# A change to a kernel

A Trainium2 kernel in raw Bass. Each change is traced through the code before it is run; then its result is given, and at the end why.

## The inputs

From the reference program:

~~~python
kernel_name = 'mk_perceiver_d1_seqx_r2_0f4abe'
~~~

The reference program's inputs, by name, type and shape:

~~~text
x: float32 [16, 64, 512]
ctx_1024: float32 [16, 512, 512]
L0_xattn_Wq: float32 [512, 512]
L0_xattn_bq: float32 [512]
L0_xattn_Wk: float32 [512, 512]
L0_xattn_bk: float32 [512]
L0_xattn_Wv: float32 [512, 512]
L0_xattn_bv: float32 [512]
L0_attn_x_proj_w: float32 [1024, 512]
L0_attn_dt_proj_w: float32 [1024, 512]
L0_attn_dt_proj_b: float32 [1024]
L0_attn_A_log: float32 [1024, 16]
L0_attn_D: float32 [1024]
L0_attn_B_proj_w: float32 [16, 512]
L0_attn_C_proj_w: float32 [16, 512]
L0_attn_conv_w: float32 [1024, 1, 4]
L0_attn_conv_b: float32 [1024]
L0_attn_out_proj_w: float32 [512, 1024]
L0_ffn_gate_weight: float32 [16, 512]
L0_ffn_e_bias: float32 [16]
L0_ffn_gate_proj: float32 [16, 256, 512]
L0_ffn_up_proj: float32 [16, 256, 512]
L0_ffn_down_proj: float32 [16, 512, 256]
~~~

## The kernel

This version passes the check below. Parts that the changes do not touch are left out, as marked.

~~~python
from contextlib import ExitStack
import concourse.bass as bass
from concourse import mybir
ALU = mybir.AluOpType
ACT = mybir.ActivationFunctionType
F32 = mybir.dt.float32
I32 = mybir.dt.int32
U32 = mybir.dt.uint32
AX_X = mybir.AxisListType.X
P = 128
D = 512
DC = D // P
T = 64
NB = 16
S_CTX = 512
KEYS = S_CTX // 2
KC = KEYS // P
G = 4
GB = NB // G
GT = GB * T
NT = GT // P
NU = 2 * GB
TI = T // 2
H = 8
DH = D // H
Q = H * TI
QB = Q // P
DI = 1024
NBK = DI // P
NS = 16
SW = NBK * GT
TAPS = 4
E = 16
TOPK = 4
# ... lines 35 to 41 stand in the diff
NUS = [2 * n for n in GBS]
# ... lines 43 to 49 stand in the diff
BLOCKS = [(TOPK * c + E * (P - 1)) // P for c in CAP]
# ... lines 51 to 58 stand in the diff
EPS = 1e-5
RESET = 1e30
C_BQ = 0
# ... lines 62 to 65 left out
C_D = C_CB + NBK
C_A = C_D + NBK
C_BK = C_A + NBK * NS
C_EB = C_BK + DC * H
C_T4 = C_EB + E
# ... lines 71 to 90 stand in the diff
            if k >= 1:
                out += [("wctx", UNIT0[g] + k - 1)] * 2
            if k == 1 and g >= 2:
                out += [("position", g - 2)]
                if g - 2 == WAVES[WAVE_OF[g - 2]][-1]:
# ... lines 96 to 103 left out
def perceiver_block(nc, x, ctx_t, ctx_n, wq_t, wk_w, wv_t, xp_t, dt_t, bc_t, ow_t, gate_t,
                    eg_t, eu_t, ed_t, params, bc_dram, out):
    with ExitStack() as es:
        def sb(name, cols, dtype=F32, stack=es):
            return stack.enter_context(nc.sbuf_tensor(name, [P, cols], dtype))
        def sem(name):
            return es.enter_context(nc.semaphore(name))
# ... lines 111 to 114 left out
        sb8 = [nrm_[0:H, 0:NUS[g] * Q].rearrange("p (u h i) -> p u h i", u=NUS[g], h=H) for g in range(NGR)]
        bcT = [nrm_[0:2 * NS, 0:GTS[g]] for g in range(NGR)]
        fx_ = sb("ffn_x", NT * D)
        fx = fx_[:, :].rearrange("p (n d) -> p n d", d=D)
        xT_ = sb("normed_t", DC * GT)
        xT = [xT_[:, 0:DC * GTS[g]].rearrange("p (c t) -> p c t", c=DC) for g in range(NGR)]
        ow_ = sb("out_w", NBK * D)
        ow = ow_[:, :].rearrange("p (k d) -> p k d", k=NBK)
        dA_ = sb("decay", 2 * SW)
# ... lines 124 to 130 stand in the diff
        bcs = [bcs_[:, s * 2 * GT:(s + 1) * 2 * GT] for s in range(2)]
        par = sb("params", C_END)
        gwt_ = sb("gate_weights", DC * E)
        gwt = gwt_[:, :].rearrange("p (c n) -> p c n", c=DC)
        ident = par[:, C_ID:C_ID + P]
# ... lines 136 to 188 left out
        w_dn = [v[:, 2 * DC * I:].rearrange("p (c d) -> p c d", c=IC) for v in wb_]
        xbT = [sb(f"block_x_t_{s}", D)[:, :].rearrange("p (c t) -> p c t", c=DC) for s in range(2)]
        route_ = sb("route_scratch", 4 * QB * KEYS)
# ... lines 192 to 205 stand in the diff
            return v[:, 1024:1024 + DC * GTS[c]].rearrange("p (c t) -> p c t", c=DC)
        xd = [nc.dram_tensor(f"dispatched_{w}", (ROWS[w], D), F32, kind="Internal").ap() for w in range(len(WAVES))]
        yd = [nc.dram_tensor(f"expert_out_{w}", (BLOCKS[w] * P, D), F32, kind="Internal").ap() for w in range(len(WAVES))]
        bank = [es.enter_context(nc.psum_tensor(f"bank{i}", [P, 512], F32)) for i in range(8)]
# ... lines 210 to 222 left out
        gu_in = [sem(f"gate_up_w_in{s}") for s in range(NW)]
        dn_in = [sem(f"down_w_in{s}") for s in range(NW)]
        xb_in = [sem(f"block_x_in{s}") for s in range(NX)]
        yb_out = [sem(f"block_y_out{s}") for s in range(NX)]
# ... lines 227 to 229 left out
        bc_out = sem("bc_written")
# ... lines 231 to 239 left out
        a_full = sem("bankA_full")
        a_free = sem("bankA_free")
        d_full = sem("bankD_full")
        d_free = sem("bankD_free")
        sb8_rdy = sem("qbk_ready")
        q_full = sem("ctx_queries_full")
        q_free = sem("ctx_queries_copied")
        s_full = sem("scores_full")
# ... lines 248 to 258 left out
        dl_rdy = sem("delta_ready")
        ys_rdy = sem("y_started")
        da_rdy = sem("decay_ready")
# ... lines 262 to 268 stand in the diff
        lg_rdy = sem("logits_ready")
        mask_rdy = sem("route_mask_ready")
        pos_rdy = sem("positions_ready")
# ... lines 272 to 276 left out
        xt_rdy = sem("block_x_t_ready")
# ... lines 278 to 281 left out
        y_rdy = sem("block_y_ready")
# ... lines 283 to 290 left out
        def _(sp):
            def load_ctx_t(n):
                if n < 2 * NB:
                    if n >= 2:
                        sp.wait_ge(s_full, n - 1)
# ... lines 296 to 311 left out
            def store_bc(g):
                sp.wait_ge(bc_rdy, g + 1)
                sp.dma_start(bc_of(g), bcT[g]).then_inc(bc_out, 16)
                sp.wait_ge(bc_out, 16 * (g + 1))
            def load_bc(k):
                if k >= 2:
                    sp.wait_ge(step_done, k - 1)
                g = k // NS
                src = bc_of(g).rearrange("(w s) t -> s w t", w=2)[k % NS]
                sp.dma_start(bcs[k % 2][:, 0:2 * GTS[g]].rearrange("p (w t) -> p w t", w=2),
                             src.unsqueeze(0).to_broadcast([P, 2, GTS[g]])).then_inc(bc_in[k % 2], 16)
# ... lines 323 to 325 left out
            def load_gate_up(w, j):
                q = BLOCK0[w] + j
                e = expert_of(w, j)
                if q >= NW:
                    sp.wait_ge(gu_full, q - NW + 1)
                for p, t in enumerate((eg_t, eu_t)):
                    sp.dma_start(wb_[q % NW][:, p * DC * I:(p + 1) * DC * I],
                                 t[bass.DynSlice(e, 1)].rearrange("o (p c) i -> p (o c i)", p=P)).then_inc(gu_in[q % NW], 16)
            def load_down(w, j):
                q = BLOCK0[w] + j
                e = expert_of(w, j)
                if q >= NW:
                    sp.wait_ge(y_full, q - NW + 1)
                sp.dma_start(wb_[q % NW][:, 2 * DC * I:],
                             ed_t[bass.DynSlice(e, 1)].rearrange("o (p c) d -> p (o c d)", p=P)).then_inc(dn_in[q % NW], 16)
# ... lines 341 to 353 left out
            def store_out(n, t):
                sp.wait_ge(comb_done, n + 1)
                sp.dma_start(out[t * P:(t + 1) * P], xs[:, t, :]).then_inc(out_done, 16)
            sp.dma_start(par[:, :], params).then_inc(par_in, 16)
            x_v = x.rearrange("(n p) d -> p n d", p=P)
            sp.dma_start(xs[:, 0:NTS[0], :], x_v[:, 0:NTS[0], :]).then_inc(x_in, 16)
            sp.dma_start(wq, wq_t.rearrange("(c p) e -> p c e", p=P)).then_inc(wq_in, 16)
            sp.dma_start(wkt, wk_w.rearrange("(c p) e -> p c e", p=P)).then_inc(wk_in, 16)
# ... lines 362 to 364 left out
            sp.dma_start(wv, wv_t.rearrange("(c p) e -> p c e", p=P)).then_inc(wv_in, 16)
            sp.dma_start(xs[:, NTS[0]:, :], x_v[:, NTS[0]:, :]).then_inc(xr_in, 16)
            sp.dma_start(bcw, bc_t.rearrange("(c p) e -> p c e", p=P)).then_inc(sw_in, 16)
            sp.dma_start(gwt, gate_t.rearrange("(c p) e -> p c e", p=P)).then_inc(sw_in, 16)
            sp.dma_start(ow, ow_t.rearrange("(k p) d -> p k d", p=P)).then_inc(ow_in, 16)
# ... lines 370 to 376 left out
            for g in range(NGR - 1):
                for s in range(LEAD):
                    load_bc(g * NS + s + 2)
                for k in range(NUS[g + 1]):
                    n = UNIT0[g + 1] + k + 1
                    load_ctx_t(n + 1)
# ... lines 383 to 402 stand in the diff
                    for j in range(NW):
                        load_gate_up(w, j)
                        load_down(w, j)
                    for j in range(NX):
                        load_block_x(w, j)
                for j in range(-2, n + 1):
                    if 0 <= j + 2 < n - NX:
                        load_block_x(w, j + 2 + NX)
                    if 0 <= j + 1 < n - NW:
                        load_gate_up(w, j + 1 + NW)
                    if 0 <= j - 1 < n - NW:
                        load_down(w, j - 1 + NW)
# ... lines 415 to 423 stand in the diff
                store_out(len(WTILES[0]) + i, t)
            sp.wait_ge(out_done, 16 * NTILES)
        @block.tensor
        def _(pe):
            ja, jd, norms = Count(), Count(), Count()
            ha = {}
            def job_a():
                if ja.n >= 2:
                    pe.wait_ge(a_free, ja.n - 1)
                ja.n += 1
                return bank[6 + (ja.n - 1) % 2]
            def job_d():
                if jd.n >= 2:
                    pe.wait_ge(d_free, jd.n - 1)
                jd.n += 1
                return bank[4 + (jd.n - 1) % 2]
            def transposes(src, n):
                per = 512 // (n * P)
                for c0 in range(0, DC, per):
# ... lines 443 to 447 left out
                    mm.then_inc(a_full, 1)
# ... lines 449 to 452 left out
            def ffn_logits(c):
# ... lines 454 to 463 left out
                mm.then_inc(a_full, 1)
            def positions(c):
# ... lines 466 to 471 left out
                for t in range(NTS[c]):
# ... lines 473 to 476 left out
                    mm = pe.matmul(o, tri_[:, :], at(TILE0[c] + t), start=not before, stop=True)
                mm.then_inc(a_full, 1)
                if c == WAVES[w][-1]:
                    b = job_a()
                    for v in WTILES[w]:
                        mm = pe.matmul(b[:, 0:E], ones8[:, :].to_broadcast([P, P]), at(v), start=(v == WTILES[w][0]), stop=(v == WTILES[w][-1]))
                    mm.then_inc(a_full, 1)
            def attn_prep(g):
                if g == 0:
                    pe.wait_ge(wq_in, 16)
                pe.wait_ge(a_free, ja.n)
                for m in range(DC):
                    b = job_a()
                    for c in range(DC):
                        mm = pe.matmul(b[:, 0:GTS[g]], wq[:, c, m * P:(m + 1) * P], xT[g][:, c, :],
# ... lines 492 to 502 stand in the diff
                    pe.wait_ge(wk_in, 16)
                gt = GTS[g]
                for c in range(DC):
                    for mp in range(DC // 2):
# ... lines 507 to 510 left out
                        for k in range(2):
                            m = 2 * mp + k
                            for hh in range(2):
                                r = slice(hh * DH, (hh + 1) * DH)
                                mm = pe.matmul(pair[hh][:, k * gt:(k + 1) * gt], wkt[r, m, c * P:(c + 1) * P],
                                               qT[g][r, m, :], start=True, stop=True)
                        mm.then_inc(q_full, 1)
                pe.wait_ge(q_free, (g + 1) * QPAIRS)
                pe.wait_ge(sb8_rdy, g + 1)
# ... lines 520 to 581 left out
            def projections(g):
# ... lines 583 to 585 left out
                pe.wait_ge(a_free, ja.n)
                b = job_a()
                for c in range(DC):
                    mm = pe.matmul(b[0:2 * NS, 0:gt], bcw[:, c, :], xT[g][:, c, :], start=(c == 0), stop=(c == DC - 1))
                mm.then_inc(a_full, 1)
                for w, landed in ((dtw, dtw_in), (xp, xpw_in)):
                    pe.wait_ge(landed, 16 * (g + 1))
                    for k in range(0, NBK, 2):
                        b = job_a()
                        for kk in range(2):
                            for c in range(DC):
                                mm = pe.matmul(b[:, kk * gt:(kk + 1) * gt], w[:, c, (k + kk) * P:(k + kk + 1) * P],
                                               xT[g][:, c, :], start=(c == 0), stop=(c == DC - 1))
                        mm.then_inc(a_full, 1)
            def out_proj(g):
                if g == 0:
                    pe.wait_ge(ow_in, 16)
                pe.wait_ge(step_done, NS * (g + 1))
                for t in range(NTS[g]):
                    b = job_d()
                    for k in range(NBK):
                        mm = pe.matmul(b[:, :], acc[g][:, k, t * P:(t + 1) * P], ow[:, k, :],
                                       start=(k == 0), stop=(k == NBK - 1))
# ... lines 609 to 619 stand in the diff
                pe.wait_ge(gu_in[q % NW], 32 * (q // NW + 1))
                if q >= 2:
                    pe.wait_ge(h_rdy, q - 1)
                o = bank[2 + q % 2][:, :].rearrange("p (g i) -> p g i", g=2)
                for c in range(DC):
                    mm = pe.matmul(o, xbT[q % 2][:, c, :], w_gu[q % NW][:, :, c, :], start=(c == 0), stop=(c == DC - 1))
                mm.then_inc(gu_full, 1)
            def hidden_t(q):
# ... lines 628 to 630 left out
                for c in range(IC):
                    mm = pe.transpose(b[:, c * P:(c + 1) * P], v[:, c, :], ident)
                mm.then_inc(a_full, 1)
                ha[q] = ja.n
# ... lines 635 to 649 stand in the diff
                    if 0 <= j + 1 < n:
                        gate_up(q0 + j + 1)
                    if 0 <= j - 1:
# ... lines 653 to 661 stand in the diff
            norm_transposes(0, NTS[0])
            attention(0)
            norm_transposes(0, NTS[0])
            projections(0)
            norm_transposes(NT, NTS[1])
            for g in range(NGR - 1):
                attention(g + 1)
                norm_transposes(0, NTS[g + 1])
# ... lines 670 to 678 stand in the diff
            experts(1)
        @block.scalar
        def _(act):
            ja, chain, norms = Count(), Count(), Count()
            def step(ins):
                chain.n += 1
                ins.then_inc(act_step, 1)
                act.wait_ge(act_step, chain.n)
            def job_a():
                ja.n += 1
                act.wait_ge(a_full, ja.n)
                return bank[6 + (ja.n - 1) % 2]
            def norm_std(n, var=mv_, std=rstd, first=0):
                norms.n += 1
                act.wait_ge(var_rdy, norms.n)
                v = var[:, :].rearrange("p (n k) -> p n k", k=2)
                act.activation(std[:, first:first + n], v[:, first:first + n, 1], ACT.Sqrt, bias=epsc[:, 0:1])\
                   .then_inc(std_rdy, 1)
            def norm_copy(dst, n):
                flat = dst.rearrange("p c t -> p (c t)")
                for c in range(n):
                    b = job_a()
                    ins = act.activation(flat[:, c * 512:(c + 1) * 512], b[:, :], ACT.Copy)
                    ins.then_inc(a_free, 1)
            def ffn_logits(c):
                n = NTS[c]
                norm_copy(ffn_xT(c), n)
                act.wait_ge(a_free, ja.n)
                act.nop().then_inc(fxt_rdy, 1)
# ... lines 708 to 710 left out
                act.activation(lgs[:, 0:n * E], b[:, 0:n * E], ACT.Exp, scale=-1.0).then_inc(a_free, 1)
                act.wait_ge(a_free, ja.n)
                act.nop().then_inc(lg_rdy, 1)
            def positions(c):
# ... lines 715 to 718 left out
                act.activation(pos[:, 0:n * E], b[:, 0:n * E], ACT.Copy).then_inc(a_free, 1)
                act.wait_ge(a_free, ja.n)
                act.nop().then_inc(pos_rdy, 1)
                if c == WAVES[WAVE_OF[c]][-1]:
# ... lines 723 to 725 left out
                    act.activation(cnt[:, :], b[:, 0:E], ACT.Copy).then_inc(a_free, 1)
                    act.wait_ge(a_free, ja.n)
                    act.nop().then_inc(cnt_rdy, 1)
            def attn_prep(g):
                for m in range(DC):
                    b = job_a()
# ... lines 732 to 737 stand in the diff
                if len(lead) > DC:
                    scan_decay(g - 1, lead.pop(0))
                for c in range(DC):
                    q = QT[g][:, :, c, :].rearrange("p u (mp k hh i) -> p mp hh k u i", mp=2, k=2, hh=2)
                    for mp in range(DC // 2):
                        n = g * QPAIRS + c * DC // 2 + mp
                        act.wait_ge(q_full, n + 1)
                        for hh in range(2):
                            ins = act.activation(q[:, mp, hh],
                                                 X[n % 2][hh][:, 0:2 * GTS[g]].rearrange("p (k u i) -> p k u i", k=2, u=NUS[g]),
                                                 ACT.Copy)
                        ins.then_inc(q_free, 1)
# ... lines 750 to 755 stand in the diff
                    act.wait_ge(t_full, n - 1)
                for qb in range(QB):
                    ins = act.activation(prob[n % 2][:, qb, :], bank[n % 2][:, qb * KEYS:(qb + 1) * KEYS], ACT.Exp,
                                         bias=nmax[:, n % 2 * QB + qb:n % 2 * QB + qb + 1],
                                         accum_out=rsum[:, n % 2 * QB + qb:n % 2 * QB + qb + 1])
                ins.then_inc(p_exp, 1)
            def normalise(n):
                act.wait_ge(sum_rdy, n + 1)
                for qb in range(QB):
                    ins = act.activation(prob[n % 2][:, qb, :], prob[n % 2][:, qb, :], ACT.Copy,
                                         scale=rsum[:, n % 2 * QB + qb:n % 2 * QB + qb + 1])
                ins.then_inc(p_nrm, 1)
            def keep_ctx(g, k):
                for half in range(2):
                    b = job_a()
                    act.activation(QT[g][:, k, 2 * half:2 * half + 2, :].rearrange("p c q -> p (c q)"), b[:, :], ACT.Copy)\
                       .then_inc(a_free, 1)
            def copy_probs(n):
                act.wait_ge(t_full, n + 1)
                if n >= 2:
                    act.wait_ge(a_full, CTX_DONE[n - 2])
# ... lines 777 to 789 left out
            def proj_dt(g, k0):
# ... lines 791 to 795 left out
                ins.then_inc(a_free, 1)
            def proj_x(g, k0):
# ... lines 798 to 804 left out
                for kk in range(2):
                    k = k0 + kk
                    w = C_CW + k * TAPS + TAPS - 1
                    ins = act.activation(u[g][:, k, :], b[:, kk * gt:(kk + 1) * gt], ACT.Identity,
                                         bias=par[:, C_CB + k:C_CB + k + 1], scale=par[:, w:w + 1])
                ins.then_inc(a_free, 1)
            def softplus_exp(g):
                act.wait_ge(a_free, CONV_JOBS[g])
                step(act.activation(sp_tmp[g], del_s[g], ACT.Abs))
                act.activation(sp_tmp[g], sp_tmp[g], ACT.Exp, scale=-1.0).then_inc(act_step, 1)
# ... lines 815 to 818 left out
            def silu(g):
                act.wait_ge(conv_done, (g + 1) * NBK // 2)
# ... lines 821 to 828 stand in the diff
                ins.then_inc(ys_rdy, 1)
                act.wait_ge(ys_rdy, g + 1)
            def scan_decay(g, j, first=0, end=NBK):
                n = g * NS + j
                gt = GTS[g]
                if j == 0 and first == 0:
                    act.wait_ge(dl_rdy, g + 1)
                if n >= 2 and first == 0:
                    act.wait_ge(scan_rd, n - 1)
                for k in range(first, end):
                    c = C_A + k * NS + j
                    ins = act.activation(dA[n % 2][:, k * gt:(k + 1) * gt], dlt[g][:, k, :], ACT.Exp,
                                         scale=par[:, c:c + 1])
                if end == NBK:
                    ins.then_inc(da_rdy, 1)
            def attention_units(g):
                for k in range(NUS[g]):
# ... lines 846 to 857 left out
                    if now:
                        scan_decay(g - 1, now[0], NBK // 2)
                    copy_probs(n)
                    for s in now[1:]:
# ... lines 862 to 868 stand in the diff
                for k in range(0, NBK, 2):
                    proj_dt(g, k)
                    if late:
                        scan_decay(g - 1, late.pop(0))
# ... lines 873 to 879 left out
                silu(g)
                if g + 1 < NGR:
# ... lines 882 to 888 stand in the diff
            def keep_y(q):
# ... lines 890 to 896 stand in the diff
            def experts(w):
                q0, n = BLOCK0[w], BLOCKS[w]
                for j in range(-2, n + 1):
# ... lines 900 to 902 left out
                        gate_tanh(q0 + j + 1)
                    if 0 <= j - 1:
# ... lines 905 to 920 stand in the diff
            norm_std(NTS[0], mv1_, rstd1)
            norm_copy(xT[0], NTS[0])
# ... lines 923 to 926 left out
            for g in range(NGR - 1):
                scan_decay(g, 0)
                scan_decay(g, 1)
                y_start(g)
                if g > 0:
# ... lines 932 to 944 stand in the diff
            positions(NGR - 1)
            experts(1)
        @block.vector
        def _(dve):
            jd, chain, norms, stats = Count(), Count(), Count(), Count()
            def step(ins):
                chain.n += 1
                ins.then_inc(dve_step, 1)
                dve.wait_ge(dve_step, chain.n)
            def job_d():
                jd.n += 1
                dve.wait_ge(d_full, jd.n)
                return bank[4 + (jd.n - 1) % 2]
            def norm_stats(tile0, n, var=mv_, std=rstd, first=0):
                for t in range(n):
                    step(dve.bn_stats(st_[:, 6 * t:6 * t + 6], xs[:, tile0 + t, :]))
                for t in range(n):
                    ins = dve.bn_aggr(var[:, 2 * (first + t):2 * (first + t) + 2], st_[:, 6 * t:6 * t + 6])
                stats.n += 1
                ins.then_inc(var_rdy, 1)
                dve.wait_ge(std_rdy, stats.n)
                step(dve.reciprocal(std[:, first:first + n], std[:, first:first + n]))
            def norm_apply(tile0, n, slot, var=mv_, std=rstd, first=0):
                for t in range(n):
                    q = first + t
                    ins = dve.tensor_scalar(nrm[:, slot + t, :], xs[:, tile0 + t, :], var[:, 2 * q:2 * q + 1],
                                            std[:, q:q + 1], ALU.subtract, ALU.mult)
                norms.n += 1
                ins.then_inc(nrm_rdy, 1)
# ... lines 974 to 977 left out
            def ffn_norm(c):
                norm_stats(TILE0[c], NTS[c])
# ... lines 980 to 999 stand in the diff
                                  bank[n % 2][:, :].rearrange("p (b k) -> p b k", b=QB), AX_X, ALU.max,
                                  negate=True).then_inc(nm_rdy, 1)
            def add_tiles(g):
                for t in range(NTS[g]):
                    b = job_d()
                    tile = xs[:, TILE0[g] + t, :]
                    dve.tensor_tensor(tile, tile, b[:, :], ALU.add).then_inc(d_free, 1)
                dve.wait_ge(d_free, jd.n)
            def conv_pads(g):
                for s in range(2):
                    ins = dve.memset(xi[g][s][:, :, 0:TAPS - 1], 0.0)
                ins.then_inc(pad_rdy, 1)
            def conv(g, k0):
                n = g * NBK // 2 + k0 // 2
                dve.wait_ge(a_free, CONV_JOBS[g] + k0 // 2 + 1)
                for q in range(TAPS - 1):
                    for kk in range(2):
# ... lines 1017 to 1020 left out
                        ins = dve.scalar_tensor_tensor(out=v, in0=src, scalar=w, in1=v, op0=ALU.mult, op1=ALU.add)
                    if q < TAPS - 2:
                        step(ins)
                ins.then_inc(conv_done, 1)
            def scan_inputs(g):
# ... lines 1026 to 1034 left out
                dve.memset(first, RESET).then_inc(dl_rdy, 1)
                dve.wait_ge(dl_rdy, g + 1)
# ... lines 1037 to 1040 left out
            def scan_step(g, j, parts=range(SCAN_PARTS)):
                n = g * NS + j
                gt = GTS[g]
                sw = NBK * gt
                h = hs_[:, 0:sw]
                h3 = h.rearrange("p (k t) -> p k t", k=NBK)
                bs, cs = (bcs[n % 2][:, w * gt:(w + 1) * gt].unsqueeze(1).to_broadcast([P, NBK, gt]) for w in range(2))
                if 0 in parts:
                    dve.wait_ge(bc_in[n % 2], 16 * (n // 2 + 1))
                    step(dve.tensor_tensor(h3, u[g], bs, ALU.mult))
                if 1 in parts:
                    dve.wait_ge(da_rdy, n + 1)
                    dve.tensor_tensor_scan(h, dA[n % 2][:, 0:sw], h, 0.0, ALU.mult, ALU.add).then_inc(scan_rd, 1)
                    dve.wait_ge(scan_rd, n + 1)
                if 2 in parts:
                    step(dve.tensor_tensor(h3, h3, cs, ALU.mult))
# ... lines 1057 to 1063 stand in the diff
                rk1, rk2 = (r[:, 0:nt * n * n] for r in route_buffers(c)[0:2])
                gt = rk1.rearrange("p (t i j) -> p t i j", t=nt, i=n)
                eq = rk2.rearrange("p (t i j) -> p t i j", t=nt, i=n)
                for t in range(nt):
# ... lines 1068 to 1070 left out
                    ins = dve.tensor_tensor(eq[:, t], other, mine, ALU.is_equal)
# ... lines 1072 to 1179 left out
            def hidden(q):
# ... lines 1181 to 1184 left out
                dve.tensor_tensor(o, o, b[:, I:2 * I], ALU.mult).then_inc(h_rdy, 1)
            def combine(n, t):
                dve.wait_ge(yg_in[n % 2], 16 * TOPK * (n // 2 + 1))
                tile = xs[:, t, :]
                for k in range(TOPK):
                    c = t * TOPK + k
                    ins = dve.scalar_tensor_tensor(out=tile, in0=yg_[n % 2][:, k, :], scalar=wk[:, c:c + 1], in1=tile,
# ... lines 1192 to 1194 left out
                ins.then_inc(comb_done, 1)
# ... lines 1196 to 1198 left out
            dve.memset(fx_[:, :], 0.0).then_inc(zero_rdy, 1)
            conv_pads(0)
            dve.wait_ge(par_in, 16)
            step(dve.tensor_scalar(par[:, C_BQ:C_BQ + DC], par[:, C_BQ:C_BQ + DC], DH ** -0.5, None, ALU.mult))
            step(dve.tensor_scalar(par[:, C_D:C_D + NBK], par[:, C_D:C_D + NBK], 0.5, None, ALU.mult))
            dve.wait_ge(aexp, 1)
            step(dve.tensor_scalar(par[:, C_A:C_A + NBK * NS], par[:, C_A:C_A + NBK * NS], -1.0, None, ALU.mult))
# ... lines 1206 to 1212 stand in the diff
                    norm_stats(NTS[0], NTILES - NTS[0], mv1_, rstd1, NTS[0])
                neg_max(k)
                invert_sums(k)
            add_tiles(0)
            dve.nop().then_inc(x1_rdy, 1)
# ... lines 1218 to 1222 left out
            scan_inputs(0)
            dve.wait_ge(cst_rdy, 1)
            step(dve.tensor_copy(iota[:, :], iota_i[:, :]))
# ... lines 1226 to 1233 stand in the diff
                        route(g - 1)
                for k in range(NUS[g + 1]):
                    n = UNIT0[g + 1] + k
# ... lines 1237 to 1245 left out
                    for s in now[1:]:
                        scan_step(g, s)
                    if k == 1 and g >= 1:
                        slots(g - 1)
# ... lines 1250 to 1257 stand in the diff
                conv_pads(g + 1)
# ... lines 1259 to 1285 stand in the diff
                    add_tiles(NGR - 1)
                    ffn_norm(NGR - 1)
                    route(NGR - 1)
# ... lines 1289 to 1294 left out
        def _(pool):
            pool.iota(iota_i[:, IO_B:IO_B + 1], [[1, 1]], base=0, channel_multiplier=1)
            pool.iota(iota_i[:, IO_J:IO_J + JMAX], [[P, JMAX]], base=0, channel_multiplier=0)
            for w in range(len(WAVES)):
                pool.iota(iota_i[:, IO_C + w * E:IO_C + (w + 1) * E], [[CAP[w], E]], base=0, channel_multiplier=0)
# ... lines 1300 to 1312 stand in the diff
                    for k in range(TOPK):
                        i = (TILE0[c] + t) * TOPK + k
                        pool.indirect_dma_start(xd[WAVE_OF[c]], bass.IndirectOffsetOnAxis(slot[:, i:i + 1].bitcast(U32), 0),
                                                fx[:, t, :], None).then_inc(dispatched, 16)
            def collect(n, w, t):
                if n >= 2:
                    pool.wait_ge(comb_done, n - 1)
                for k in range(TOPK):
                    i = t * TOPK + k
# ... lines 1322 to 1328 stand in the diff
                pool.wait_ge(yslot_rdy, w + 1)
                for s in range(NX):
                    pool.wait_ge(yb_out[s], 16 * len(range(s, end, NX)))
                for i, t in enumerate(WTILES[w]):
                    collect(w * len(WTILES[0]) + i, w, t)
def kernel(**inputs):
# ... lines 1335 to 1365 left out
    for name, v in data.items():
        v = np.ascontiguousarray(v)
        arrays[f"in_{name}"] = v
        args.append(nc.dram_tensor(f"in_{name}", v.shape, F32, kind="ExternalInput").ap())
    args.append(nc.dram_tensor("bc_scratch", (G, 2 * NS, GT), F32, kind="Internal").ap())
    args.append(nc.dram_tensor("out_0", (G * GT, D), F32, kind="ExternalOutput").ap())
# ... lines 1372 to 1374 left out
~~~

## The check

Each version is built for the chip and then run in the instruction-level simulator with its race detector on. The run must end, and the outputs must be finite and agree with the reference within bounds. A version can fail by a data race, a semaphore race, a deadlock, NaN or inf, wrong values, a read of memory that it has not written, or a refusal by the build. The simulator fills memory that was never written with NaN and refuses most reads of bytes that still belong to an earlier tile.

## Change 1, to the kernel above

~~~diff
--- before.py
+++ after.py
@@ -35,7 +35,7 @@
 I = 256
 IC = I // P
 NG = 4
-GBS = (4, 4, 4, 4)
+GBS = (2, 4, 4, 4, 2)
 NGR = len(GBS)
 GTS = [n * T for n in GBS]
 NTS = [n // P for n in GTS]
@@ -43,7 +43,7 @@
 TILE0 = [sum(NTS[:g]) for g in range(NGR)]
 UNIT0 = [sum(NUS[:g]) for g in range(NGR)]
 NTILES = sum(NTS)
-WAVES = ((0, 1), (2, 3))
+WAVES = ((0, 1, 2), (3, 4))
 WAVE_OF = [w for g in range(NGR) for w in range(len(WAVES)) if g in WAVES[w]]
 WTILES = [[TILE0[g] + t for g in gs for t in range(NTS[g])] for gs in WAVES]
 CAP = [P * len(t) for t in WTILES]
@@ -51,8 +51,7 @@
 BLOCK0 = [sum(BLOCKS[:w]) for w in range(len(WAVES))]
 ROWS = [E * c + b * P - TOPK * c for c, b in zip(CAP, BLOCKS)]
 CLEAR_ROWS = 512
-CLEARS = [(w, r, min(r + CLEAR_ROWS, ROWS[w])) for w in range(len(WAVES)) for r in range(0, ROWS[w], CLEAR_ROWS)]
-CLEAR_UNITS = range(8, 16)
+CLEAR_UNITS = [range(1, UNIT0[2]), range(UNIT0[2] + 2, UNIT0[3] + 2)]
 JMAX = max(CAP) // P
 NW = 3
 NX = 3
@@ -71,20 +70,36 @@
 C_T16 = C_T4 + NG * NG
 C_ID = C_T16 + E * E
 C_END = C_ID + P
-LEAD, TAIL, PRE = 4, 2, 2
+LEAD = 4
+UNIT_STATES = [NS - 8] * (NGR - 2) + [4]
+TAIL = [2] * (NGR - 2) + [1]
+PRE = [2] * (NGR - 2) + [1]
+LATE = LEAD + UNIT_STATES[-1] + TAIL[-1] + PRE[-1]
 LN_AFTER = 3
 SCAN_PARTS = 4
 STATS_UNIT = 3
 def unit_states(g, k):
-    n = NS - LEAD - TAIL - 2
+    n = UNIT_STATES[g]
     return list(range(LEAD + k * n // NUS[g + 1], LEAD + (k + 1) * n // NUS[g + 1]))
-def scan_parts(q):
-    return [(n // SCAN_PARTS, n % SCAN_PARTS) for n in range(SCAN_PARTS, NS * SCAN_PARTS)
-            if (n - SCAN_PARTS) * (BLOCKS[0] + 1) // ((NS - 1) * SCAN_PARTS) - 1 == q]
+def scan_work():
+    n0, n1 = (NGR - 2) * NS + LATE, NGR * NS
+    todo = [(n, p, GBS[n // NS] * (2 if p == 1 else 1)) for n in range(n0, n1) for p in range(SCAN_PARTS)]
+    total = sum(v for _, _, v in todo)
+    out = {j: [] for j in range(-1, BLOCKS[0])}
+    gone = 0
+    for n, p, v in todo:
+        out[gone * (BLOCKS[0] + 1) // total - 1].append((n, p))
+        gone += v
+    return out
+SCAN_WORK = scan_work()
+def step_of(n, part):
+    return next(j for j, v in SCAN_WORK.items() if (n, part) in v)
+OUT_STEP = step_of((NGR - 1) * NS - 1, SCAN_PARTS - 1) + 1
+ADD_STEP = OUT_STEP + 1
 def a_jobs():
     out = [("norm", 0)] * NTS[0]
     for g in range(NGR):
-        out += [("q", g)] * DC
+        out += [("q", g)] * DC + [("key_bias", g)]
         if g >= 2:
             out += [("ffn_norm", g - 2)] * NTS[g - 2] + [("logits", g - 2)]
         for k in range(NUS[g] + 1):
@@ -124,7 +139,6 @@
         dA = [dA_[:, s * SW:(s + 1) * SW] for s in range(2)]
         hs_ = sb("state", SW)
         acc_ = sb("y_acc", SW)
-        acc = [acc_[:, 0:NBK * GTS[g]].rearrange("p (k t) -> p k t", k=NBK) for g in range(NGR)]
         del_1 = sb("delta_odd", SW)
         u_1 = sb("u_odd", SW)
         bcs_ = sb("bc_bcast", 4 * GT)
@@ -192,14 +206,17 @@
         hid = [sb(f"hidden_{s}", I)[:, :] for s in range(2)]
         hidT = [sb(f"hidden_t_{s}", I)[:, :].rearrange("p (c t) -> p c t", c=IC) for s in range(2)]
         yg_ = [sb(f"y_top_{s}", TOPK * D)[:, :].rearrange("p (k d) -> p k d", k=TOPK) for s in range(2)]
-        sb("unused", DC * 2 * NS)
+        sb("unused", DC * 2 * NS + SW + NBK * GTS[-1])
+        acc_last = sb("y_acc_last", NBK * GTS[-1])
+        acc_s = [(acc_ if g < NGR - 1 else acc_last)[:, 0:NBK * GTS[g]] for g in range(NGR)]
+        acc = [v.rearrange("p (k t) -> p k t", k=NBK) for v in acc_s]
         xb = [sb(f"block_x_{s}", D)[:, :] for s in range(NX)]
         yb = [sb(f"block_y_{s}", D)[:, :] for s in range(NX)]
         pick_ = sb("route_pick", 2 * TOPK * NT * E)
         def route_buffers(c):
             n = NT * E * E
             if c < NGR - 2:
-                return hs_[:, 0:n], hs_[:, n:2 * n], hs_[:, 2 * n:2 * n + 2 * TOPK * NT * E]
+                return hs_[:, 0:n], hs_[:, n:2 * n], hs_[:, 2 * n:3 * n]
             return route_[:, 0:n], route_[:, n:2 * n], pick_[:, :]
         def ffn_xT(c):
             v = pp_ if c < NGR - 2 else route_
@@ -262,7 +279,7 @@
         scan_rd = sem("decay_read")
         step_done = sem("scan_step_done")
         zero_rdy = sem("zero_rows_ready")
-        cleared = sem("dispatch_rows_cleared")
+        cleared = [sem(f"dispatch_rows_cleared_{w}") for w in range(len(WAVES))]
         cst_rdy = sem("index_constants_ready")
         fx_rdy = sem("ffn_x_ready")
         fxt_rdy = sem("ffn_x_t_ready")
@@ -383,20 +400,23 @@
                     load_ctx_n(n)
                     for s in unit_states(g, k):
                         load_bc(g * NS + s + 2)
-                for s in range(NS - TAIL, NS):
-                    load_bc(g * NS + s)
+                s = LEAD + UNIT_STATES[g]
+                for t in range(TAIL[g]):
+                    load_bc(g * NS + s + t + 2)
                 load_proj(g + 1)
-                if g + 1 == NGR - 1:
-                    for j in range(NW):
-                        load_gate_up(0, j)
-                        load_down(0, j)
-                store_bc(g + 1)
-                load_bc((g + 1) * NS)
-                load_bc((g + 1) * NS + 1)
-            sp.wait_ge(ys_rdy, NGR)
+                if g + 1 < NGR - 1:
+                    store_bc(g + 1)
+                    load_bc((g + 1) * NS)
+                    load_bc((g + 1) * NS + 1)
+            for j in range(NW):
+                load_gate_up(0, j)
+                load_down(0, j)
+            store_bc(NGR - 1)
+            for t in range(TAIL[-1], TAIL[-1] + PRE[-1]):
+                load_bc((NGR - 2) * NS + LEAD + UNIT_STATES[-1] + t + 2)
+            sp.wait_ge(dl_rdy, NGR)
             for j in range(NX):
                 load_block_x(0, j)
-            load_bc((NGR - 1) * NS + 2)
             for w in range(len(WAVES)):
                 n = BLOCKS[w]
                 if w > 0:
@@ -415,9 +435,9 @@
                     if 0 <= j - 1:
                         store_block_y(w, j - 1)
                     if w == 0:
-                        for state, part in scan_parts(j):
-                            if part == SCAN_PARTS - 1 and state + 2 < NS:
-                                load_bc((NGR - 1) * NS + state + 2)
+                        for k, part in SCAN_WORK.get(j - 1, []):
+                            if part == SCAN_PARTS - 1 and k + 2 < NGR * NS:
+                                load_bc(k + 2)
                     elif j % 2 == 0 and (j - 6) // 2 in range(len(WTILES[0])):
                         store_out((j - 6) // 2, WTILES[0][(j - 6) // 2])
             for i, t in enumerate(WTILES[1]):
@@ -492,11 +512,11 @@
                                        start=(c == 0), stop=(c == DC - 1))
                     mm.then_inc(a_full, 1)
                 pe.wait_ge(a_free, ja.n)
-                b = job_d()
+                b = job_a()
                 for m in range(DC):
                     mm = pe.matmul(b[0:H, 0:GTS[g]], par[:, C_BK + m * H:C_BK + (m + 1) * H], qT[g][:, m, :],
                                    start=(m == 0), stop=(m == DC - 1))
-                mm.then_inc(d_full, 1)
+                mm.then_inc(a_full, 1)
                 if g >= 2:
                     ffn_logits(g - 2)
                 if g == 0:
@@ -609,11 +629,11 @@
                     mm.then_inc(d_full, 1)
             def block_x_t(q):
                 pe.wait_ge(xb_in[q % NX], 16 * (q // NX + 1))
-                if q >= 2:
-                    pe.wait_ge(xt_rdy, q - 1)
+                if q >= 1:
+                    pe.wait_ge(xt_rdy, q)
                 v = xb[q % NX].rearrange("t (p c) -> t c p", c=DC)
                 for c in range(DC):
-                    mm = pe.transpose(bank[q % 2][:, c * P:(c + 1) * P], v[:, c, :], ident)
+                    mm = pe.transpose(bank[0][:, c * P:(c + 1) * P], v[:, c, :], ident)
                 mm.then_inc(xt_full, 1)
             def gate_up(q):
                 pe.wait_ge(xt_rdy, q + 1)
@@ -635,15 +655,14 @@
             def down(q):
                 pe.wait_ge(a_free, ha.pop(q))
                 pe.wait_ge(dn_in[q % NW], 16 * (q // NW + 1))
-                if q >= 2:
-                    pe.wait_ge(y_rdy, q - 1)
+                if q >= 1:
+                    pe.wait_ge(y_rdy, q)
                 for c in range(IC):
-                    mm = pe.matmul(bank[4 + q % 2][:, :], hidT[q % 2][:, c, :], w_dn[q % NW][:, c, :],
+                    mm = pe.matmul(bank[1][:, :], hidT[q % 2][:, c, :], w_dn[q % NW][:, c, :],
                                    start=(c == 0), stop=(c == IC - 1))
                 mm.then_inc(y_full, 1)
             def experts(w):
                 q0, n = BLOCK0[w], BLOCKS[w]
-                pe.wait_ge(d_free, jd.n)
                 for j in range(-2, n + 1):
                     if j + 2 < n:
                         block_x_t(q0 + j + 2)
@@ -653,9 +672,11 @@
                         down(q0 + j - 1)
                     if 0 <= j < n:
                         hidden_t(q0 + j)
-                    if w == 0 and j == 0:
+                    if w == 0 and j == OUT_STEP:
+                        out_proj(NGR - 2)
+                    if w == 0 and j == ADD_STEP + 1:
                         ffn_logits(NGR - 2)
-                    if w == 0 and j == 4:
+                    if w == 0 and j == ADD_STEP + 4:
                         positions(NGR - 2)
             pe.wait_ge(par_in, 16)
             pe.wait_ge(ones_rdy, 1)
@@ -670,9 +691,9 @@
                 projections(g + 1)
                 if g + 2 < NGR:
                     norm_transposes(NT, NTS[g + 2])
-                out_proj(g)
+                    out_proj(g)
+            pe.wait_ge(d_free, jd.n)
             experts(0)
-            pe.wait_ge(y_rdy, BLOCK0[1])
             out_proj(NGR - 1)
             ffn_logits(NGR - 1)
             positions(NGR - 1)
@@ -732,6 +753,7 @@
                     o = qT[g][:, m, :].rearrange("p (b two i) -> p b i two", two=2, i=TI)
                     act.activation(o, b[:, 0:GTS[g]].rearrange("p (b i two) -> p b i two", two=2, i=TI), ACT.Identity,
                                    bias=par[:, C_BQ + m:C_BQ + m + 1], scale=DH ** -0.5).then_inc(a_free, 1)
+                key_bias(g)
                 if g >= 2:
                     ffn_logits(g - 2)
                 lead = list(range(2, LEAD + 2)) if g > 0 else []
@@ -750,6 +772,16 @@
                     if lead:
                         scan_decay(g - 1, lead.pop(0))
                 assert not lead
+            def key_bias(g):
+                b = job_a()
+                if g:
+                    act.wait_ge(bc_out, 16 * g)
+                for h in range(H):
+                    ins = act.activation(sb8[g][:, :, h, :], b[0:H, 0:GTS[g]].rearrange("p (u i) -> p u i", u=NUS[g]),
+                                         ACT.Copy, scale=ident[0:H, h:h + 1])
+                ins.then_inc(a_free, 1)
+                act.wait_ge(a_free, ja.n)
+                act.nop().then_inc(sb8_rdy, 1)
             def exps(n):
                 act.wait_ge(nm_rdy, n + 1)
                 if n >= 2:
@@ -821,8 +853,8 @@
                 act.activation(th_tmp[g], u_s[g], ACT.Tanh, scale=0.5).then_inc(tanh_rdy, 1)
             def y_start(g):
                 act.wait_ge(dl_rdy, g + 1)
-                if g > 0:
-                    act.wait_ge(d_full, sum(1 + n for n in NTS[:g + 1]) + sum(NTS[:g]))
+                if 0 < g < NGR - 1:
+                    act.wait_ge(d_full, sum(NTS[:g + 1]) + sum(NTS[:g]))
                 for k in range(NBK):
                     ins = act.activation(acc[g][:, k, :], th_tmp[g][:, k * GTS[g]:(k + 1) * GTS[g]], ACT.Copy,
                                          scale=par[:, C_D + k:C_D + k + 1])
@@ -862,7 +894,8 @@
                         scan_decay(g - 1, s)
                 keep_ctx(g, NUS[g] - 1)
             def projections(g):
-                late = list(range(NS - TAIL + 1, NS)) if g > 0 else []
+                s = LEAD + UNIT_STATES[g - 1] + 2
+                late = list(range(s + TAIL[g - 1] - (PRE[g - 1] > 1), min(NS, s + TAIL[g - 1] + PRE[g - 1]))) if g > 0 else []
                 norm_std(NTS[g])
                 norm_copy(xT[g], NTS[g])
                 proj_bc(g)
@@ -882,7 +915,7 @@
                     norm_copy(xT[g + 1], NTS[g + 1])
             def block_x_t(q):
                 act.wait_ge(xt_full, q + 1)
-                act.activation(xbT[q % 2].rearrange("p c t -> p (c t)"), bank[q % 2][:, :], ACT.Copy).then_inc(xt_rdy, 1)
+                act.activation(xbT[q % 2].rearrange("p c t -> p (c t)"), bank[0][:, :], ACT.Copy).then_inc(xt_rdy, 1)
             def gate_tanh(q):
                 act.wait_ge(gu_full, q + 1)
                 act.activation(hid[q % 2], bank[2 + q % 2][:, 0:I], ACT.Tanh, scale=0.5).then_inc(th_rdy, 1)
@@ -890,7 +923,7 @@
                 act.wait_ge(y_full, q + 1)
                 if q >= NX:
                     act.wait_ge(yb_out[q % NX], 16 * (q // NX))
-                act.activation(yb[q % NX], bank[4 + q % 2][:, :], ACT.Copy).then_inc(y_rdy, 1)
+                act.activation(yb[q % NX], bank[1][:, :], ACT.Copy).then_inc(y_rdy, 1)
             def hidden_t(q):
                 b = job_a()
                 act.activation(hidT[q % 2].rearrange("p c t -> p (c t)"), b[:, 0:I], ACT.Copy).then_inc(a_free, 1)
@@ -905,16 +938,16 @@
                         keep_y(q0 + j - 1)
                     if 0 <= j < n:
                         hidden_t(q0 + j)
-                    if w == 0 and j == 0:
+                    if w == 0 and j == ADD_STEP:
+                        norm_std(NTS[NGR - 2])
+                    if w == 0 and j == ADD_STEP + 1:
                         ffn_logits(NGR - 2)
-                    if w == 0 and j == 4:
+                    if w == 0 and j == ADD_STEP + 4:
                         positions(NGR - 2)
                     if w == 0:
-                        if j == -1:
-                            scan_decay(NGR - 1, 2)
-                        for state, part in scan_parts(j):
-                            if part == 1 and state + 2 < NS:
-                                scan_decay(NGR - 1, state + 2)
+                        for k, part in SCAN_WORK.get(j - 1, []):
+                            if part == 1 and k + 2 < NGR * NS:
+                                scan_decay((k + 2) // NS, (k + 2) % NS)
             act.wait_ge(par_in, 16)
             act.activation(par[:, C_A:C_A + NBK * NS], par[:, C_A:C_A + NBK * NS], ACT.Exp).then_inc(aexp, 1)
             act.wait_ge(ones_rdy, 1)
@@ -932,13 +965,10 @@
                     norm_std(NTS[g - 1])
                 attn_prep(g + 1)
                 attention_units(g + 1)
-                scan_decay(g, NS - TAIL)
+                scan_decay(g, LEAD + UNIT_STATES[g] + 2)
                 attn_end(g + 1)
                 projections(g + 1)
-            scan_decay(NGR - 1, 0)
-            scan_decay(NGR - 1, 1)
             y_start(NGR - 1)
-            norm_std(NTS[NGR - 2])
             experts(0)
             norm_std(NTS[NGR - 1])
             ffn_logits(NGR - 1)
@@ -980,20 +1010,12 @@
                 if c:
                     dve.wait_ge(dispatched, 16 * TOPK * TILE0[c])
                 else:
-                    dve.wait_ge(cleared, 16 * len(CLEARS))
+                    dve.wait_ge(cleared[0], 16 * len(range(0, ROWS[0], CLEAR_ROWS)))
                 for t in range(NTS[c]):
                     ins = dve.tensor_scalar(fx[:, t, :], xs[:, TILE0[c] + t, :], mv_[:, 2 * t:2 * t + 1],
                                             rstd[:, t:t + 1], ALU.subtract, ALU.mult)
                 ins.then_inc(fx_rdy, 1)
                 dve.wait_ge(fx_rdy, c + 1)
-            def key_bias(g):
-                b = job_d()
-                dve.wait_ge(bc_out, 16 * g) if g else None
-                v = b[0:H, 0:GTS[g]].rearrange("p (u i) -> p u i", u=NUS[g]).unsqueeze(2).to_broadcast([H, NUS[g], H, TI])
-                m = ident[0:H, 0:H].unsqueeze(1).unsqueeze(3).to_broadcast([H, NUS[g], H, TI])
-                dve.tensor_tensor(sb8[g], v, m, ALU.mult).then_inc(d_free, 1)
-                dve.wait_ge(d_free, jd.n)
-                dve.nop().then_inc(sb8_rdy, 1)
             def neg_max(n):
                 dve.wait_ge(s_full, n + 1)
                 dve.tensor_reduce(nmax[:, n % 2 * QB:(n % 2 + 1) * QB],
@@ -1057,7 +1079,7 @@
                 if 3 in parts:
                     if j == 0:
                         dve.wait_ge(ys_rdy, g + 1)
-                    dve.tensor_tensor(acc_[:, 0:sw], acc_[:, 0:sw], h, ALU.add).then_inc(step_done, 1)
+                    dve.tensor_tensor(acc_s[g], acc_s[g], h, ALU.add).then_inc(step_done, 1)
                     dve.wait_ge(step_done, n + 1)
             def rank(out, v, n, tie, c):
                 nt = NTS[c]
@@ -1206,7 +1228,6 @@
             dve.wait_ge(x_in, 16)
             norm_stats(0, NTS[0], mv1_, rstd1)
             norm_apply(0, NTS[0], 0, mv1_, rstd1)
-            key_bias(0)
             for k in range(NUS[0]):
                 if k == STATS_UNIT:
                     dve.wait_ge(xr_in, 16)
@@ -1226,8 +1247,6 @@
             scan_step(0, 0)
             for g in range(NGR - 1):
                 for s in range(LEAD):
-                    if s == LEAD - 2:
-                        key_bias(g + 1)
                     if s > 0:
                         scan_step(g, s)
                     if s == 1 and g >= 1:
@@ -1250,8 +1269,8 @@
                         if g - 1 == WAVES[0][-1]:
                             block_table(0)
                             out_slots(0)
-                late = list(range(NS - TAIL - 2, NS))
-                for s in range(TAIL):
+                late = list(range(LEAD + UNIT_STATES[g], LEAD + UNIT_STATES[g] + TAIL[g] + PRE[g]))
+                for s in range(TAIL[g]):
                     scan_step(g, late.pop(0))
                 add_tiles(g + 1)
                 dve.nop().then_inc(x1_rdy, 1)
@@ -1259,27 +1278,31 @@
                 norm(g + 1)
                 if g + 2 < NGR:
                     norm_apply(TILE0[g + 2], NTS[g + 2], NT, mv1_, rstd1, TILE0[g + 2])
-                for s in range(PRE):
+                for s in range(PRE[g]):
                     scan_step(g, late.pop(0))
                 for k in range(0, NBK, 2):
                     conv(g + 1, k)
                 scan_inputs(g + 1)
-                scan_step(g + 1, 0, parts=(0, 1, 2))
-                add_tiles(g)
-                ffn_norm(g)
-                scan_step(g + 1, 0, parts=(3,))
+                if g + 1 < NGR - 1:
+                    scan_step(g + 1, 0, parts=(0, 1, 2))
+                    add_tiles(g)
+                    ffn_norm(g)
+                    scan_step(g + 1, 0, parts=(3,))
             for w in range(len(WAVES)):
                 q0, n = BLOCK0[w], BLOCKS[w]
                 for j in range(-1, n):
                     if j + 1 < n:
                         hidden(q0 + j + 1)
                     if w == 0:
-                        if j == 1:
+                        if j == ADD_STEP:
+                            add_tiles(NGR - 2)
+                            ffn_norm(NGR - 2)
+                        if j == ADD_STEP + 2:
                             route(NGR - 2)
-                        if j == 5:
+                        if j == ADD_STEP + 5:
                             slots(NGR - 2)
-                        for state, part in scan_parts(j):
-                            scan_step(NGR - 1, state, parts=(part,))
+                        for k, part in SCAN_WORK[j]:
+                            scan_step(k // NS, k % NS, parts=(part,))
                     elif j >= 2 and j % 2 == 0 and (j - 2) // 2 in range(len(WTILES[0])):
                         combine((j - 2) // 2, WTILES[0][(j - 2) // 2])
                 if w == 0:
@@ -1300,13 +1323,17 @@
             pool.wait_ge(ones_rdy, 1)
             pool.affine_select(tri_[:, :], hs_[:, 0:P], [[1, P]], ALU.is_gt, 0.0, base=0, channel_multiplier=-1)\
                 .then_inc(cst_rdy, 1)
-            pool.wait_ge(zero_rdy, 1)
-            for i, (w, first, end) in enumerate(CLEARS):
-                n = CLEAR_UNITS[i * len(CLEAR_UNITS) // len(CLEARS)]
-                pool.wait_ge(s_full, n)
-                v = xd[w][first:end].rearrange("(p r) d -> p r d", p=P)
-                pool.dma_start(v, fx_[:, 0:D].unsqueeze(1).to_broadcast([P, (end - first) // P, D])).then_inc(cleared, 16)
-            pool.wait_ge(cleared, 16 * len(CLEARS))
+            def clear(w):
+                rows = [(r, min(r + CLEAR_ROWS, ROWS[w])) for r in range(0, ROWS[w], CLEAR_ROWS)]
+                for i, (first, end) in enumerate(rows):
+                    pool.wait_ge(s_full, CLEAR_UNITS[w][i * len(CLEAR_UNITS[w]) // len(rows)])
+                    v = xd[w][first:end].rearrange("(p r) d -> p r d", p=P)
+                    if w == 0:
+                        z = fx_[:, 0:D].unsqueeze(1).to_broadcast([P, (end - first) // P, D])
+                    else:
+                        z = xd[0][ROWS[0] - (end - first):].rearrange("(p r) d -> p r d", p=P)
+                    pool.dma_start(v, z).then_inc(cleared[w], 16)
+                pool.wait_ge(cleared[w], 16 * len(rows))
             def dispatch(c):
                 pool.wait_ge(slot_rdy, c + 1)
                 for t in range(NTS[c]):
@@ -1322,7 +1349,11 @@
                     pool.indirect_dma_start(yg_[n % 2][:, k, :], None, yd[w],
                                             bass.IndirectOffsetOnAxis(yslot[:, i:i + 1].bitcast(U32), 0))\
                         .then_inc(yg_in[n % 2], 16)
-            for c in range(NGR):
+            pool.wait_ge(zero_rdy, 1)
+            clear(0)
+            dispatch(0)
+            clear(1)
+            for c in range(1, NGR):
                 dispatch(c)
             for w in range(len(WAVES)):
                 end = BLOCK0[w] + BLOCKS[w]
~~~

### Trace

**1. Diff in order.**
- GBS becomes (2,4,4,4,2), and WAVES becomes ((0,1,2),(3,4)).
- The clear list is split per wave.
- UNIT_STATES, TAIL and PRE become per-group values, and LATE is new. SCAN_WORK, OUT_STEP and ADD_STEP are new.
- a_jobs gains `key_bias`.
- `acc_last` is added, "unused" grows, and the third hs_ routing slice grows to 512 columns.
- `cleared` becomes two semaphores.
- SP: load_bc, weight and block loads are reordered, with dl_rdy replacing ys_rdy.
- PE: key bias moves to banks 6/7, block transposes to bank 0 and down to bank 1. out_proj(3) moves into the experts.
- ACT: key_bias is added, the y_start threshold changes, and the decay schedule changes.
- DVE: key_bias is removed, accumulation goes through acc_s, and late scans are interleaved.
- Pool: wave 1 is cleared from the tail of xd[0].

**2. Shapes.** NTS=[1,2,2,2,1], NUS=[4,8,8,8,4], UNIT0=[0,4,12,20,28] and TILE0=[0,1,3,5,7]. CAP=[640,384]. BLOCKS is 4592//128=35 and 3568//128=27. ROWS is 7680+4480=12160 and 4608+3456=8064. The output stays at 1024 rows. `bc_scratch` keeps G=4 planes while NGR is 5. Its 32768 elements equal 32·1024, but the body of `bc_of` is left out, so the index for group 4 cannot be checked.

**3. SCAN_WORK.** LATE=4+4+1+1=10, so n0=48+10=58 and n1=80. Group 3 has six steps of weight 20, and group 4 has sixteen of weight 10, for a total of 280. The last part starts at 278, and 278·36//280−1=34, the last key. Step 63 part 3 starts at 116, and 116·36//280−1=13. Hence OUT_STEP=14 and ADD_STEP=15.

**4. Are all decays produced once, in order?** For g=3, the loop makes j=0,1, the lead makes 2..5, and units 4..7 shifted by two make 6..9. `scan_decay(g, LEAD + UNIT_STATES[g] + 2)` makes 10. `late` is range(11,12), giving 11. The expert loop makes k+2 from 60 to 79. For g=0 the direct call makes 14 and late is range(15,16). Nothing is missing.

**5. B/C loads.** For g=3 these are 2..5, 6..9, the tail load 58 (j=10), then 59 after the loop, then 60 onward after each part 3. Load 59 waits step_done>=58, met by DVE's PRE step j=9, which needs load 57, already issued. Load 64 reads group 4 after `store_bc(NGR - 1)` has waited for bc_out. Group 2 ends with 46, 47 and then 48, 49. Each slot is reused only after `sp.wait_ge(step_done, k - 1)`.

**6. Can the expert loop lock?** DVE at j runs part 1 of k. ACT at j+1 makes decay k+2 after scan_rd reaches k+1. In group 4, k+2 part 1 is 20 weight units later, and an iteration takes 7.8, so DVE needs it at j+2 or later. Group 3 is looser. SP at J+1 waits on keep_y(J), which needs hidden(J) from DVE iteration J−1; DVE part 0 of k+2 comes no earlier than J+1. The waits point backward.

**7. The j=14..20 events.** PE at 14 runs out_proj(3) after hidden_t(14), waiting step_done>=64. DVE finishes step 63 at 13 and needs only hidden(14) first. DVE at 15 runs hidden(16), fed by PE and ACT work of iteration 15, then add_tiles(3). ACT's norm_std(15) follows its tanh and copies. Logits at 16 precede route at 17; positions at 19 precede slots at 20. The a-bank order is hidden_t and then logits on both engines.

**8. Single-buffered banks.** Bank 0: `pe.wait_ge(xt_rdy, q)` requires the copy of q−1, made by ACT one iteration earlier. Bank 1: `pe.wait_ge(y_rdy, q)` requires keep_y(q−1), likewise earlier. xbT[q%2] is overwritten after xt_full q+1, by which time gate_up(q−2) has completed, since matmuls complete in program order, as the Trainium skill's "TensorE: Matmul & The Clock Gate" states. Out projection uses banks 4/5, so the removed `y_rdy` and per-wave `d_free` waits guarded banks the experts no longer use.

**9. key_bias on ACT.** PE orders four q jobs, bias, then logits; ACT and a_jobs match. Eight Copies scale rows 0..7 by ident columns, leaving the bias where partition equals head and 0 elsewhere, as the old mask did. The PSUM source and SBUF destination are legal for ACT. sb8 shares nrm_ with bcT and the normalised tiles. bcT's store is covered by `act.wait_ge(bc_out, 16 * g)`. The tiles were read by transposes preceding this matmul on PE. The nop increments sb8_rdy only after `act.wait_ge(a_free, ja.n)`, and PE's sb8_rdy wait remains.

**10. d counts.** y_start(3) waits 7+5=12: attention 0..3 plus out_proj 0..2. PE issues out_proj(g) only for g+2<5, matching DVE's add_tiles for g=0..2; out_proj(3) and out_proj(4) follow attention(4) on both sides. Group 4 writes acc_last while acc_ holds group 3, so its missing wait guards nothing there. DVE waits ys_rdy>=5 before adding.

**11. Clears.** Wave 0 has 24 chunks waiting at most s_full 11; ffn_norm(0), after 12 units, waits all 24. Wave 1 waits 14..21 and sits between dispatch(0) and dispatch(1); ffn_norm(1) needs only dispatch(0), and ffn_norm(2) comes after 28 units. No lock. The source is xd[0] rows 11648..12159 (or the last 384), cleared and waited. Could dispatch(0) be scattering there, since `dispatched` is not awaited? The iota gives expert bases in steps of 640, so with rank below CAP slots stay below 10240. The slots body is left out, but the bases and ROWS agree. Dispatches 1 and 2 follow clear(1)'s completion.

**12. Routing space and waves.** The third slice is 512; five tiles·4·16=320 would exceed the old 256 if a whole wave is handled there. Three slices take 1536 of hs_'s 2048. Group 4's k==1 exists with four units, so block_table(0) is reached before the gate_up loads. Wave 1 combines at j=2..10 and stores at j=6..14, inside 27.

**13. Placement.** "unused" grows by 3072 columns and acc_last takes 1024. The allocation stacks are left out, so neither the total nor the overlay can be formed. `sp.wait_ge(dl_rdy, NGR)` lets xb load while y_start(4) reads th_tmp. Whether they share bytes depends on unseen lines. The padding grew by SW plus group 4's width, which moves xb away from its old place, but this stays open.

**14. Weighing.** No printed line gives a failure. The riskiest new access is clear(1)'s read of xd[0]'s tail. It is closed by `pool.wait_ge(cleared[w], 16 * len(rows))` in clear(0) and by the slot bases. The open doubts are xb's placement (a race) and `bc_of(4)`. The expected outcome is a pass.

Verdict before the run: it passes the check (chance of passing: 70 in 100).

### Result

The version passed the check. It also gave the right result on a Trainium2 chip.

## Why change 1 passed

A near version deadlocked:

~~~text
DeadlockException: Deadlock detected!
simulate(): machine quiescent with 9 timeline(s) still parked — deadlock:
  Core 0: PE waits for DVE, DVE waits for PL, PL waits for PE.
  Core 0: PE is stuck at I-5372 (EventSemaphore, just before kernel.py:466): ffn_x_ready (Sem169) is 2 and must be >= 3. DVE I-10670 (TensorScalarPtr, kernel.py:1015) would add 1, but comes 1 instruction after I-10669, where DVE is stuck; 2 more instructions would add to it.
[cut]
~~~

From that version to this one:

~~~diff
--- before.py
+++ after.py
@@ -52,5 +52,5 @@
 ROWS = [E * c + b * P - TOPK * c for c, b in zip(CAP, BLOCKS)]
 CLEAR_ROWS = 512
-CLEAR_UNITS = [range(1, UNIT0[2]), range(UNIT0[2] + 2, 2 * NB)]
+CLEAR_UNITS = [range(1, UNIT0[2]), range(UNIT0[2] + 2, UNIT0[3] + 2)]
 JMAX = max(CAP) // P
 NW = 3
~~~

The riskiest spot is Pool's queue: `clear(1)` stands before `dispatch(1)`, and each clear chunk waits on a score count. `ROWS[1]` is 8064, so there are 16 chunks. With `range(UNIT0[2] + 2, UNIT0[3] + 2)`, which is 14..21, the last chunk waits for `s_full` 21. PE reaches that in group 3. The earlier `ffn_logits(1)` needs `ffn_norm(1)`, which waits `dispatched` 16·4·1 = 64, and `dispatch(0)` supplies that before `clear(1)`. Pool then reaches `dispatch(1)` in time for `ffn_norm(2)`, which waits 16·4·3 = 192.

The near version used `range(UNIT0[2] + 2, 2 * NB)`, which is 14..31. Its chunk 14 waits for 14 + 14·18//16 = 29. Groups 0 to 3 give only 28. Unit 29 belongs to group 4, behind `ffn_logits(2)` in `attn_prep(4)`, which needs `ffn_x_ready` 3. That comes from `ffn_norm(2)`, which needs `dispatch(1)`, which is queued on Pool behind chunk 14. The message names this ring: PE waits for DVE, DVE for PL, PL for PE, with `ffn_x_ready` at 2. The two semaphores of the DVE and Pool waits are cut from it and are likely `dispatched` and `s_full`. The deciding rule comes from the code: an engine passes its waits in queue order, so a wait ahead of `dispatch(1)` must not need work that depends on `dispatch(1)`.

The trace in hindsight. Step 11 decided it: wave 1 waits 14..21, `ffn_norm(1)` needs only `dispatch(0)`, and `ffn_norm(2)` comes after 28 units, so the bound of 21 leaves no ring. It recounts correctly. The trace then named the read of the tail of `xd[0]` as the riskiest access and did not single out the upper end of `CLEAR_UNITS[1]`: by the counts above, a wait may not exceed 28, and the near version's 29 did. Step 2 (`bc_of(4)`), step 11 (the slots body) and step 13 (where `xb` lies, the space total) rested on left-out lines. The clean run with the race detector, and the right result on the chip, settle these doubts for this version.

To carry over. When a clear or other paced job sits ahead of a dispatch on one queue, compute the largest count it waits for, and check that the producer can reach that count without needing that dispatch.
